# Re-partitioning the GRU gate accumulators across PSUM banks, with new tensor-engine waits in the recurrent loop

A Trainium2 kernel in raw Bass, reviewed for correctness before it was run.

## The reference

~~~python
import numpy as np
import jax
import jax.numpy as jnp
def _softmax(x, axis=-1):
    return jax.nn.softmax(x, axis=axis)
def _gelu(x):
    return jax.nn.gelu(x, approximate=True)
def _silu(x):
    return jax.nn.silu(x)
def _sigmoid(x):
    return jax.nn.sigmoid(x)
def _layernorm(x, axis=-1, eps=1e-05):
    m = jnp.mean(x, axis=axis, keepdims=True)
    v = jnp.var(x, axis=axis, keepdims=True)
    return (x - m) / jnp.sqrt(v + eps)
def _scatter_add(tgt, idx, src, axis=0):
    return tgt.at[idx].add(src)
def _segment_sum(src, seg, n):
    return jax.ops.segment_sum(src, seg, n)
kernel_name = 'mk_cond_resid_d2_seqx_r8_415984'
def setup_inputs(seed: int=0):
    np.random.seed(seed)
    _w = jnp.asarray
    def _rec_inputs():
        import jax
        import jax.numpy as jnp
        _rk = jax.random.key(seed)
        x = -1.394e-06 + 0.9999 * jax.random.normal(jax.random.fold_in(_rk, 1), (32, 32, 256), jnp.float32)
        _lenS = 32 - jax.random.randint(jax.random.fold_in(_rk, 7), (32,), 0, max(1, 32 // 4) + 1, jnp.int32)
        _lenS2 = 32 - jax.random.randint(jax.random.fold_in(_rk, 8), (32,), 0, max(1, 32 // 4) + 1, jnp.int32)
        cond_2048 = -0.00499425 + 1.0058 * jax.random.normal(jax.random.fold_in(_rk, 11), (32, 256), jnp.float32)
        return (x, cond_2048)
    x, cond_2048 = _rec_inputs()
    def _L0_cond_setup():
        import jax, jax.numpy as jnp
        import numpy as np
        B, T, D = (16, 128, 256)
        key = jax.random.key(seed)
        k0, k1, k2, k3 = jax.random.split(key, 4)
        scale = 1.0 / np.sqrt(D)
        return {'initial_state': jax.random.normal(k0, (B, D), jnp.float32), 'inputs': jax.random.normal(k1, (B, T, D), jnp.float32), 'W_ih': jax.random.normal(k2, (D, 3 * D), jnp.float32) * scale, 'W_hh': jax.random.normal(k3, (D, 3 * D), jnp.float32) * scale, 'b_ih': jnp.zeros((3 * D,), jnp.float32), 'b_hh': jnp.zeros((3 * D,), jnp.float32)}
    _L0_cond_all = _L0_cond_setup()
    _L0_cond_in = {k: v for k, v in _L0_cond_all.items() if k in ('W_ih', 'W_hh', 'b_ih', 'b_hh')}
    del _L0_cond_all
    def _L1_cond_setup():
        import jax, jax.numpy as jnp
        import numpy as np
        HEADS = 16
        EPS = 1e-06
        def _rms_norm(x, g):
            xf = x.astype(jnp.float32)
            y = xf * jax.lax.rsqrt(jnp.mean(xf * xf, axis=-1, keepdims=True) + EPS)
            return y.astype(x.dtype) * g
        key = jax.random.key(seed)
        ks = jax.random.split(key, 6)
        b, n, dim, emb_dim = (4, 256, 256, 256)
        d_head = dim // HEADS
        return {'x': jax.random.normal(ks[0], (b, n, dim), jnp.float32), 'emb': jax.random.normal(ks[1], (b, 1, emb_dim), jnp.float32), 'W_emb': jax.random.normal(ks[2], (emb_dim, 2 * dim), jnp.float32) * emb_dim ** (-0.5), 'b_emb': jnp.zeros((2 * dim,), jnp.float32), 'g_norm': jnp.ones((dim,), jnp.float32), 'W_qkv': jax.random.normal(ks[3], (dim, 3 * dim), jnp.float32) * dim ** (-0.5), 'g_q': jnp.ones((d_head,), jnp.float32), 'g_k': jnp.ones((d_head,), jnp.float32), 'W_out': jax.random.normal(ks[4], (dim, dim), jnp.float32) * dim ** (-0.5)}
    _L1_cond_all = _L1_cond_setup()
    _L1_cond_in = {k: v for k, v in _L1_cond_all.items() if k in ('W_emb', 'b_emb', 'g_norm', 'W_qkv', 'g_q', 'g_k', 'W_out')}
    del _L1_cond_all
    return {'x': x, 'cond_2048': cond_2048, 'L0_cond_W_ih': _L0_cond_in['W_ih'], 'L0_cond_W_hh': _L0_cond_in['W_hh'], 'L0_cond_b_ih': _L0_cond_in['b_ih'], 'L0_cond_b_hh': _L0_cond_in['b_hh'], 'L1_cond_W_emb': _L1_cond_in['W_emb'], 'L1_cond_b_emb': _L1_cond_in['b_emb'], 'L1_cond_g_norm': _L1_cond_in['g_norm'], 'L1_cond_W_qkv': _L1_cond_in['W_qkv'], 'L1_cond_g_q': _L1_cond_in['g_q'], 'L1_cond_g_k': _L1_cond_in['g_k'], 'L1_cond_W_out': _L1_cond_in['W_out']}
def reference(x, cond_2048, L0_cond_W_ih, L0_cond_W_hh, L0_cond_b_ih, L0_cond_b_hh, L1_cond_W_emb, L1_cond_b_emb, L1_cond_g_norm, L1_cond_W_qkv, L1_cond_g_q, L1_cond_g_k, L1_cond_W_out):
    import jax
    import jax.numpy as jnp
    def _L0_cond_ref(initial_state, inputs, W_ih, W_hh, b_ih, b_hh):
        import jax, jax.numpy as jnp
        import numpy as np
        B, T, D = (16, 128, 256)
        def cell(h, x):
            gi = x @ W_ih + b_ih
            gh = h @ W_hh + b_hh
            i_r, i_z, i_n = jnp.split(gi, 3, axis=-1)
            h_r, h_z, h_n = jnp.split(gh, 3, axis=-1)
            r = jax.nn.sigmoid(i_r + h_r)
            z = jax.nn.sigmoid(i_z + h_z)
            n = jnp.tanh(i_n + r * h_n)
            h_new = (1.0 - z) * n + z * h
            return (h_new, h_new)
        xs = jnp.swapaxes(inputs, 0, 1)
        _, hs = jax.lax.scan(cell, initial_state, xs)
        return jnp.swapaxes(hs, 0, 1)
    def _L1_cond_ref(x, emb, W_emb, b_emb, g_norm, W_qkv, g_q, g_k, W_out):
        import jax, jax.numpy as jnp
        import numpy as np
        HEADS = 16
        EPS = 1e-06
        def _rms_norm(x, g):
            xf = x.astype(jnp.float32)
            y = xf * jax.lax.rsqrt(jnp.mean(xf * xf, axis=-1, keepdims=True) + EPS)
            return y.astype(x.dtype) * g
        b, n, dim = x.shape
        h = HEADS
        d = dim // h
        scale_shift = emb @ W_emb + b_emb
        scale, shift = jnp.split(scale_shift, 2, axis=-1)
        xn = _rms_norm(x, g_norm) * (1.0 + scale) + shift
        qkv = xn @ W_qkv
        qkv = qkv.reshape(b, n, 3, h, d)
        q, k, v = jnp.moveaxis(qkv, 2, 0)
        q = jnp.swapaxes(q, 1, 2)
        k = jnp.swapaxes(k, 1, 2)
        v = jnp.swapaxes(v, 1, 2)
        q = _rms_norm(q, g_q)
        k = _rms_norm(k, g_k)
        logits = jnp.einsum('bhqd,bhkd->bhqk', q, k) * d ** (-0.5)
        attn = jax.nn.softmax(logits, axis=-1)
        o = jnp.einsum('bhqk,bhkd->bhqd', attn, v)
        o = jnp.swapaxes(o, 1, 2).reshape(b, n, dim)
        return o + o @ W_out
    x = x + _L0_cond_ref(cond_2048, x, L0_cond_W_ih, L0_cond_W_hh, L0_cond_b_ih, L0_cond_b_hh)
    x = x + _L1_cond_ref(x, cond_2048[:, None, :], L1_cond_W_emb, L1_cond_b_emb, L1_cond_g_norm, L1_cond_W_qkv, L1_cond_g_q, L1_cond_g_k, L1_cond_W_out)
    return x
_drawn_inputs = setup_inputs
def setup_inputs(seed=0):
    import zlib
    import numpy as np
    out = dict(_drawn_inputs(seed))
    spreads = {'L0_cond_b_ih': (0.0, 0.1),
     'L0_cond_b_hh': (0.0, 0.1),
     'L1_cond_b_emb': (0.0, 0.1),
     'L1_cond_g_norm': (1.0, 0.2),
     'L1_cond_g_q': (1.0, 0.2),
     'L1_cond_g_k': (1.0, 0.582)}
    factors = {}
    for name, (base, spread) in spreads.items():
        noise = np.random.default_rng([zlib.crc32(name.encode()), seed]).standard_normal(out[name].shape)
        drawn = base * np.exp(spread * noise) if base else spread * noise
        out[name] = jnp.asarray(drawn.astype(out[name].dtype))
    for name, factor in factors.items():
        out[name] = (out[name] * factor).astype(out[name].dtype)
    return out
~~~

## The kernel before

This version failed with a data race:

~~~text
PsumBankConflict: PSUM bank conflict (core 0): Activation READ(bank0) and the earlier PE WRITE(bank0) both use PSUM bank 0, partitions 0-31, and nothing orders them: the earlier instruction is PE instruction #49 and engine Activation is only synchronized with PE instructions through #44. Two engines may not access one 2048-byte PSUM bank within the same 32-partition quadrant at the same time, reads included and whether or not their bytes overlap (here partitions 0-31 on PE and 0-127 on Activation): the bank is one single-ported RAM per partition and the hardware does not arbitrate. On trn2 the NEFF runs to completion and NRT reports TRAINIUM_NC_ERROR_TYPE_PSUM_COLLISION (NRT_EXEC_COMPLETED_WITH_ERR, code 1004), a colliding read can return corrupted data and a colliding Activation or DVE write is mostly dropped; measured for every pairing of a PE write, an Activation read or write and a DVE read or write in one block, clean across quadrants and across banks. Order the two with a semaphore wait, or put them on different banks. (neuron-cc's scheduler fences such pairs, in a pass concourse does not run; Tile serializes the accesses to each PSUM bank.)
Prior Instruction I-2019 :  PE Matmult out=[dt.float32@bank0_set+64:[[512, 32], [1, 64]]] in=[dt.float32@Whh_set+1280:[[1536, 128], [1, 64]], dt.float32@hT_set+32:[[128, 128], [1, 32]]] start_tensor_calc=False stop_tensor_calc=True tile_size=(128, 32) tile_position=(0, 0) 
[cut]
~~~

~~~python
from contextlib import ExitStack
import concourse.bass as bass
from concourse import mybir
F32 = mybir.dt.float32
BF16 = mybir.dt.bfloat16
ALU = mybir.AluOpType
ACT = mybir.ActivationFunctionType
AX = mybir.AxisListType
P = 128
B, T, D = 32, 32, 256
J = 4
C = D // J
A = D // P
G = 4
HEADS, DH = 16, 16
NT = B * T // P
BT = P // T
HC = P // DH
NB = 4
LAG_T, LAG_S, LAG_PV, LAG_Y = NB, NB + 1, NT, NT + 1
VW = BT * DH + BT
EPS = 1e-6
EMB_STEP = 3
WARM = 12
def batch(k):
    return slice(NB * k, NB * k + NB)
def build(nc, x, cond, w_ih, w_hh, b_ih, b_hh, w_emb, b_emb, g_norm, w_qkv, g_q, g_k, w_out, out, x1_dram):
    with ExitStack() as ctx:
        def sb(name, shape, dt=F32):
            return ctx.enter_context(nc.sbuf_tensor(name, shape, dt))
        def sem(name):
            return ctx.enter_context(nc.semaphore(name))
        X = sb("X", [P, T, C])
        Wih = sb("Wih", [P, A, 3 * D])
        Whh = sb("Whh", [P, A, 3 * D])
        Wemb = sb("Wemb", [P, A, 2 * D])
        Wqkv = sb("Wqkv", [P, A, 3 * D])
        Wout = sb("Wout", [P, A, D])
        bih = sb("bih", [1, 3 * D])
        bhh = sb("bhh", [1, 3 * D])
        bemb_jb = sb("bemb_jb", [P, 2, C])
        gnorm_jb = sb("gnorm_jb", [P, C])
        gq_p = sb("gq_p", [P, 1])
        gk_p = sb("gk_p", [P, 1])
        ident = sb("ident", [P, P])
        same_b = sb("same_b", [P, P])
        head_mask = sb("head_mask", [P, HC])
        ones3 = sb("ones3", [P, 32], BF16)
        bias3 = sb("bias3", [P, 4, D], BF16)
        bsum = sb("bsum", [1, 4, D])
        bhi = sb("bhi", [1, 4, D], BF16)
        blo = sb("blo", [1, 4, D])
        bmid = sb("bmid", [1, 4, D], BF16)
        warm = sb("warm", [P, 512])
        H = sb("H", [P, T + 1, C])
        hT = sb("hT", [P, 2, A, 32])
        condT = sb("condT", [P, A, 32])
        xT = sb("xT", [P, 2, A, 32])
        r_sb = sb("r_sb", [P, C])
        z_sb = sb("z_sb", [P, C])
        n_sb = sb("n_sb", [P, C])
        rh = sb("rh", [P, C])
        zh = sb("zh", [P, C])
        u_sb = sb("u_sb", [P, C])
        X1 = sb("X1", [P, T, C])
        sq_junk = sb("sq_junk", [P, 2, C])
        ssq = sb("ssq", [P, T])
        ms = sb("ms", [P, T])
        half = sb("half", [P, T])
        rms = sb("rms", [P, T])
        gain = sb("gain", [P, C])
        shift = sb("shift", [P, C])
        y0 = sb("y0", [P, C])
        y = sb("y", [P, C])
        yT = sb("yT", [P, A, B, T])
        x1tok = sb("x1tok", [P, NT, D])
        sq = sb("sq", [P, 2 * D])
        qk = sb("qk", [P, NT, 2 * D])
        qkss = sb("qkss", [P, NT, 2 * HEADS])
        qkms = sb("qkms", [P, NT, 2 * HEADS])
        qkinv = sb("qkinv", [P, NT, 2 * HEADS])
        qkr = sb("qkr", [P, NT, 2 * HEADS])
        qkn = sb("qkn", [P, 2, 2 * D])
        qT = sb("qT", [P, 2, A, P])
        kT = sb("kT", [P, A, P])
        kblk = sb("kblk", [P, 2, A, HC, P])
        vblk = sb("vblk", [P, 3, HEADS, VW])
        mx = sb("mx", [P, HEADS])
        sm = sb("sm", [P, 3, HEADS, T])
        ex = sb("ex", [P, HEADS * T])
        pT = sb("pT", [P, 2, HEADS * T])
        rden = sb("rden", [P, 4, BT])
        on = sb("on", [P, BT, 2, 2, DH])
        oT = sb("oT", [P, 2, A, BT, T])
        fin = sb("fin", [P, 2, D])
        banks = [ctx.enter_context(nc.psum_tensor(f"bank{i}", [P, 512], F32)) for i in range(8)]
        psA = [banks[0][:, 0:3 * C], banks[1][:, 0:3 * C]]
        psZ = [banks[2][:, 0:C], banks[3][:, 0:C]]
        npre = banks[4][:, 0:C]
        psE = banks[7][:, 0:2 * C]
        psR = banks[6][:, 0:T]
        psQK = [banks[4], banks[5]]
        psV = banks[6]
        psT = banks[7]
        psS = [banks[0], banks[1]]
        psO = banks[2]
        psY = banks[3]
        d_cond, d_whh, d_wih, d_bias = sem("d_cond"), sem("d_whh"), sem("d_wih"), sem("d_bias")
        d_x = [sem(f"d_x{i}") for i in range(3)]
        d_emb, d_qkv, d_out_w, d_gqk = sem("d_emb"), sem("d_qkv"), sem("d_out_w"), sem("d_gqk")
        d_x1st, d_x1ld = sem("d_x1st"), sem("d_x1ld")
        d_res = [sem("d_res0"), sem("d_res1")]
        c_warm, c_condT = sem("c_warm"), sem("c_condT")
        c_same, c_ident, c_mask, c_ones3, c_bias = (sem(s) for s in ("c_same", "c_ident", "c_mask", "c_ones3", "c_bias"))
        c_gk, c_wout, c_v = sem("c_gk"), sem("c_wout"), sem("c_v")
        p_r, p_hn, p_Z = sem("p_r"), sem("p_hn"), sem("p_Z")
        a_r, a_z, a_n = sem("a_r"), sem("a_z"), sem("a_n")
        v_rh, v_npre, v_zh, v_u, v_h, v_hT, v_xT = (sem(s) for s in (
            "v_rh", "v_npre", "v_zh", "v_u", "v_h", "v_hT", "v_xT"))
        v_x1, a_ss, p_ss, v_ms, g_half, g_rms, v_y0, v_y, v_yT = (sem(s) for s in (
            "v_x1", "a_ss", "p_ss", "v_ms", "g_half", "g_rms", "v_y0", "v_y", "v_yT"))
        p_E, v_gs = sem("p_E"), sem("v_gs")
        p_qk, p_v, p_t, p_s, p_o, p_y = (sem(s) for s in ("p_qk", "p_v", "p_t", "p_s", "p_o", "p_y"))
        a_sq, a_qk, a_rr, a_q, a_k, a_kb, a_v, a_e = (sem(s) for s in (
            "a_sq", "a_qk", "a_rr", "a_q", "a_k", "a_kb", "a_v", "a_e"))
        v_ms2, v_inv, v_ss, v_qkn, v_kb, v_mx, v_sm, v_pT, v_rd, v_on, v_oT, v_fin = (sem(s) for s in (
            "v_ms2", "v_inv", "v_ss", "v_qkn", "v_kb", "v_mx", "v_sm", "v_pT", "v_rd", "v_on", "v_oT", "v_fin"))
        x_jb = x.rearrange("b t (j c) -> j b t c", j=J)
        x1_jb = x1_dram.rearrange("b t (j c) -> j b t c", j=J)
        cond_jb = cond.rearrange("b (j c) -> j b c", j=J)
        x1_tok = x1_dram.rearrange("(n b) t d -> (b t) n d", n=NT)
        out_tok = out.rearrange("(n b) t d -> n (b t) d", n=NT)
        def rows_T(w):
            return w.rearrange("(j a i) n -> a j i n", a=A, i=32)
        XCUT = [0, 4, 12, T]
        block = ctx.enter_context(nc.Block())
        @block.sync
        def _(sp):
            for j in range(J):
                sp.dma_start(H[32 * j:32 * j + 32, 0, :], cond_jb[j]).then_inc(d_cond, 16)
            for a in range(A):
                sp.dma_start(Whh[:, a, :], rows_T(w_hh)[a]).then_inc(d_whh, 16)
            for a in range(A):
                sp.dma_start(Wemb[:, a, :], rows_T(w_emb)[a]).then_inc(d_emb, 16)
            for j in range(J):
                jb = slice(32 * j, 32 * j + 32)
                sp.dma_start(gnorm_jb[jb, :], g_norm.rearrange("(j o c) -> j o c", j=J, o=1)[j].broadcast_to([32, C])).then_inc(d_emb, 16)
                sp.dma_start(bemb_jb[jb, :, :],
                             b_emb.rearrange("(s j o c) -> j o s c", j=J, s=2, o=1)[j].broadcast_to([32, 2, C])).then_inc(d_emb, 16)
            for a in range(A):
                sp.dma_start(Wqkv[:, a, :], rows_T(w_qkv)[a]).then_inc(d_qkv, 16)
                sp.dma_start(Wout[:, a, :], w_out[P * a:P * a + P, :]).then_inc(d_out_w, 16)
            for h in range(HC):
                sp.dma_start(gq_p[DH * h:DH * h + DH, :], g_q.rearrange("(d o) -> d o", o=1)).then_inc(d_gqk, 16)
                sp.dma_start(gk_p[DH * h:DH * h + DH, :], g_k.rearrange("(d o) -> d o", o=1)).then_inc(d_gqk, 16)
            for q in range(T // 8):
                sp.wait_ge(v_x1, 8 * q + 8)
                for j in range(J):
                    sp.dma_start(x1_jb[j][:, 8 * q:8 * q + 8, :], X1[32 * j:32 * j + 32, 8 * q:8 * q + 8, :]).then_inc(d_x1st, 16)
            sp.wait_ge(d_x1st, 16 * J * (T // 8))
            sp.dma_start(x1tok[:, :, :], x1_tok).then_inc(d_x1ld, 16)
            for n in range(NT):
                sp.wait_ge(v_fin, n + 1)
                sp.dma_start(out_tok[n], fin[:, n % 2, :]).then_inc(d_res[n % 2], 16)
            for k in range(2):
                sp.wait_ge(d_res[k], 16 * (NT // 2))
        @block.gpsimd
        def _(pool):
            pool.memset(ones3[:, :], 0.0).then_inc(c_ones3, 1)
            pool.wait_ge(c_ones3, 1)
            for r in range(3):
                pool.memset(ones3[32 * r:32 * r + 1, :], 1.0).then_inc(c_ones3, 1)
                pool.wait_ge(c_ones3, 2 + r)
            pool.memset(half[:, :], -0.5).then_inc(g_half, 1)
            pool.wait_ge(g_half, 1)
            pool.memset(same_b[:, :], 0.0).then_inc(c_same, 1)
            for k in range(J):
                pool.wait_ge(c_same, 1 + k)
                v = same_b[:, :].rearrange("p (j b) -> p j b", j=J)
                pool.affine_select(out=v, in_=v, compare_op=ALU.not_equal, fill=1.0, base=-32 * k,
                                   pattern=[[0, J], [-1, 32]], channel_multiplier=1).then_inc(c_same, 1)
            pool.wait_ge(c_same, 1 + J)
            pool.memset(ident[:, :], 0.0).then_inc(c_ident, 1)
            pool.wait_ge(c_ident, 1)
            pool.affine_select(out=ident[:, :], in_=ident[:, :], compare_op=ALU.not_equal, fill=1.0, base=0,
                               pattern=[[-1, P]], channel_multiplier=1).then_inc(c_ident, 1)
            pool.wait_ge(c_ident, 2)
            pool.memset(head_mask[:, :], 1.0).then_inc(c_mask, 1)
            pool.wait_ge(c_mask, 1)
            pool.affine_select(out=head_mask[:, :], in_=head_mask[:, :], compare_op=ALU.is_ge, fill=0.0, base=0,
                               pattern=[[-DH, HC]], channel_multiplier=1).then_inc(c_mask, 1)
            pool.wait_ge(c_mask, 2)
            pool.affine_select(out=head_mask[:, :], in_=head_mask[:, :], compare_op=ALU.is_ge, fill=0.0, base=DH - 1,
                               pattern=[[DH, HC]], channel_multiplier=-1).then_inc(c_mask, 1)
            pool.wait_ge(c_mask, 3)
            for k in range(3):
                pool.memset(vblk[:, k, :, :], 0.0).then_inc(c_v, 1)
                pool.wait_ge(c_v, k + 1)
            for b in range(BT):
                for k in range(3):
                    pool.memset(vblk[32 * b:32 * b + 32, k, :, BT * DH + b:BT * DH + b + 1], 1.0).then_inc(c_v, 1)
            pool.wait_ge(c_v, 3 + 3 * BT)
            for q in range(T // G):
                pool.wait_ge(v_ms, q + 1)
                pool.tensor_tensor(rms[:, G * q:G * q + G], ms[:, G * q:G * q + G], half[:, G * q:G * q + G],
                                   ALU.pow).then_inc(g_rms, 1)
        @block.scalar
        def _(act):
            act.dma_start(bih[:, :], b_ih.rearrange("(o n) -> o n", o=1)).then_inc(d_bias, 16)
            act.dma_start(bhh[:, :], b_hh.rearrange("(o n) -> o n", o=1)).then_inc(d_bias, 16)
            for part in range(3):
                for j in range(J):
                    s = slice(XCUT[part], XCUT[part + 1])
                    act.dma_start(X[32 * j:32 * j + 32, s, :], x_jb[j][:, s, :]).then_inc(d_x[part], 16)
                if part == 0:
                    for a in range(A):
                        act.dma_start(Wih[:, a, :], rows_T(w_ih)[a]).then_inc(d_wih, 16)
            def sum_squares(t):
                act.wait_ge(v_x1, t + 1)
                if t >= 2:
                    act.wait_ge(a_ss, t - 1)
                act.activation(sq_junk[:, t % 2, :], X1[:, t, :], ACT.Square, accum_out=ssq[:, t:t + 1]).then_inc(a_ss, 1)
            for t in range(T):
                act.wait_ge(p_r, t + 1)
                if t >= 1:
                    act.wait_ge(v_rh, t)
                act.activation(r_sb[:, :], psA[t % 2][:, 0:C], ACT.Sigmoid).then_inc(a_r, 1)
                act.wait_ge(p_Z, t + 1)
                if t >= 1:
                    act.wait_ge(v_u, t)
                act.activation(z_sb[:, :], psZ[t % 2], ACT.Sigmoid).then_inc(a_z, 1)
                act.wait_ge(v_npre, t + 1)
                if t >= 1:
                    act.wait_ge(v_u, t)
                act.activation(n_sb[:, :], npre, ACT.Tanh).then_inc(a_n, 1)
                if t >= 1:
                    sum_squares(t - 1)
            sum_squares(T - 1)
            def squares(n):
                act.wait_ge(p_qk, n + 1)
                if n >= 1:
                    act.wait_ge(v_ss, n)
                act.activation(sq[:, :], psQK[n % 2][:, :], ACT.Square).then_inc(a_sq, 1)
                act.activation(qk[:, n, :], psQK[n % 2][:, :], ACT.Copy).then_inc(a_qk, 1)
            def roots(k):
                act.wait_ge(v_inv, k + 1)
                act.activation(qkr[:, batch(k), :], qkinv[:, batch(k), :], ACT.Sqrt).then_inc(a_rr, 1)
            def v_operand(n):
                act.wait_ge(p_v, n + 1)
                act.wait_ge(c_v, 3 + 3 * BT)
                if n >= 3:
                    act.wait_ge(p_o, n - 2)
                for b in range(BT):
                    rows = slice(32 * b, 32 * b + 32)
                    act.activation(vblk[rows, n % 3, :, DH * b:DH * b + DH],
                                   psV[rows, 0:D].rearrange("p (h d) -> p h d", d=DH), ACT.Copy).then_inc(a_v, 1)
            def qk_T(n):
                act.wait_ge(p_t, n + 1)
                act.wait_ge(c_gk, 2)
                if n >= 2:
                    act.wait_ge(p_s, n - 1)
                if n >= 1:
                    act.wait_ge(v_kb, n)
                act.activation(kT[:, :, :], psT[:, 2 * P:4 * P].rearrange("p (a t) -> p a t", a=A), ACT.Copy).then_inc(a_k, 1)
                act.activation(qT[:, n % 2, :, :], psT[:, 0:2 * P].rearrange("p (a t) -> p a t", a=A), ACT.Copy,
                               scale=gq_p[:, 0:1]).then_inc(a_q, 1)
                act.wait_ge(a_k, n + 1)
                for h in range(HC // 2):
                    act.activation(kblk[:, n % 2, :, h, :], kT[:, :, :], ACT.Copy,
                                   scale=head_mask[:, h:h + 1]).then_inc(a_kb, 1)
            def exps(n):
                act.wait_ge(v_sm, n + 1)
                if n >= 1:
                    act.wait_ge(v_pT, n)
                act.activation(ex[:, :], sm[:, n % 3, :, :].rearrange("p h k -> p (h k)"), ACT.Exp).then_inc(a_e, 1)
            for i in range(NT + LAG_PV + 1):
                if i < NT:
                    squares(i)
                if i % NB == NB - 1 and i < NT:
                    roots(i // NB)
                if 0 <= i - LAG_PV < NT:
                    exps(i - LAG_PV)
                if 0 <= i - LAG_T < NT:
                    qk_T(i - LAG_T)
                if 0 <= i - LAG_S < NT:
                    v_operand(i - LAG_S)
        @block.vector
        def _(dve):
            dve.memset(warm[:, :], 0.0).then_inc(c_warm, 1)
            dve.wait_ge(d_bias, 32)
            dve.tensor_tensor(bsum[:, 0, :], bih[:, 0:D], bhh[:, 0:D], ALU.add).then_inc(c_bias, 1)
            dve.tensor_tensor(bsum[:, 3, :], bih[:, D:2 * D], bhh[:, D:2 * D], ALU.add).then_inc(c_bias, 1)
            dve.tensor_copy(bsum[:, 1, :], bhh[:, 2 * D:3 * D]).then_inc(c_bias, 1)
            dve.tensor_copy(bsum[:, 2, :], bih[:, 2 * D:3 * D]).then_inc(c_bias, 1)
            dve.wait_ge(c_bias, 4)
            dve.tensor_copy(bhi[:, :, :], bsum[:, :, :]).then_inc(c_bias, 1)
            dve.wait_ge(c_bias, 5)
            dve.tensor_tensor(blo[:, :, :], bsum[:, :, :], bhi[:, :, :], ALU.subtract).then_inc(c_bias, 1)
            dve.wait_ge(c_bias, 6)
            dve.tensor_copy(bmid[:, :, :], blo[:, :, :]).then_inc(c_bias, 1)
            dve.memset(bias3[:, :, :], 0.0).then_inc(c_bias, 1)
            dve.wait_ge(c_bias, 8)
            dve.tensor_copy(bias3[0:1, :, :], bhi[:, :, :]).then_inc(c_bias, 1)
            dve.tensor_copy(bias3[32:33, :, :], bmid[:, :, :]).then_inc(c_bias, 1)
            dve.tensor_tensor(bias3[64:65, :, :], blo[:, :, :], bmid[:, :, :], ALU.subtract).then_inc(c_bias, 1)
            def part_of(t):
                return 0 if t < XCUT[1] else 1 if t < XCUT[2] else 2
            def x_transpose(t):
                dve.wait_ge(d_x[part_of(t)], 16 * J)
                if t >= 2:
                    dve.wait_ge(p_Z, t - 1)
                dve.transpose(xT[:, t % 2, :, :].rearrange("p a b -> p (a b)"), X[:, t, :]).then_inc(v_xT, 1)
            dve.wait_ge(d_cond, 16 * J)
            dve.transpose(hT[:, 0, :, :].rearrange("p a b -> p (a b)"), H[:, 0, :]).then_inc(v_hT, 1)
            dve.transpose(condT[:, :, :].rearrange("p a b -> p (a b)"), H[:, 0, :]).then_inc(c_condT, 1)
            x_transpose(0)
            x_transpose(1)
            def residual(t):
                dve.wait_ge(v_h, t + 1)
                dve.tensor_tensor(X1[:, t, :], X[:, t, :], H[:, t + 1, :], ALU.add).then_inc(v_x1, 1)
            def mean_square(q):
                dve.wait_ge(p_ss, q + 1)
                dve.tensor_scalar(ms[:, G * q:G * q + G], psR[:, G * q:G * q + G], 1.0 / D, EPS,
                                  ALU.mult, ALU.add).then_inc(v_ms, 1)
            def norm(t):
                dve.wait_ge(g_rms, t // G + 1)
                dve.wait_ge(v_x1, t + 1)
                dve.wait_ge(v_gs, 3)
                dve.scalar_tensor_tensor(out=y0[:, :], in0=X1[:, t, :], scalar=rms[:, t:t + 1], in1=gain[:, :],
                                         op0=ALU.mult, op1=ALU.mult).then_inc(v_y0, 1)
                dve.wait_ge(v_y0, t + 1)
                dve.tensor_tensor(y[:, :], y0[:, :], shift[:, :], ALU.add).then_inc(v_y, 1)
                dve.wait_ge(v_y, t + 1)
                dve.transpose(yT[:, :, :, t], y[:, :]).then_inc(v_yT, 1)
            def conditioning():
                dve.wait_ge(d_emb, 16 * (A + 2 * J))
                dve.wait_ge(p_E, 1)
                dve.scalar_tensor_tensor(out=gain[:, :], in0=psE[:, 0:C], scalar=1.0, in1=bemb_jb[:, 0, :],
                                         op0=ALU.add, op1=ALU.add).then_inc(v_gs, 1)
                dve.tensor_tensor(shift[:, :], psE[:, C:2 * C], bemb_jb[:, 1, :], ALU.add).then_inc(v_gs, 1)
                dve.wait_ge(v_gs, 1)
                dve.tensor_tensor(gain[:, :], gain[:, :], gnorm_jb[:, :], ALU.mult).then_inc(v_gs, 1)
            LAG = G + 2
            for t in range(T):
                h_new = H[:, t + 1, :]
                dve.wait_ge(a_r, t + 1)
                dve.wait_ge(p_hn, t + 1)
                dve.tensor_tensor(rh[:, :], psA[t % 2][:, C:2 * C], r_sb[:, :], ALU.mult).then_inc(v_rh, 1)
                dve.wait_ge(v_rh, t + 1)
                dve.tensor_tensor(npre, psA[t % 2][:, 2 * C:3 * C], rh[:, :], ALU.add).then_inc(v_npre, 1)
                dve.wait_ge(a_z, t + 1)
                dve.tensor_tensor(zh[:, :], z_sb[:, :], H[:, t, :], ALU.mult).then_inc(v_zh, 1)
                dve.wait_ge(a_n, t + 1)
                dve.scalar_tensor_tensor(out=u_sb[:, :], in0=z_sb[:, :], scalar=1.0, in1=n_sb[:, :],
                                         op0=ALU.subtract, op1=ALU.mult).then_inc(v_u, 1)
                dve.wait_ge(v_u, t + 1)
                dve.tensor_tensor(h_new, zh[:, :], u_sb[:, :], ALU.subtract).then_inc(v_h, 1)
                dve.wait_ge(v_h, t + 1)
                if t < T - 1:
                    dve.transpose(hT[:, (t + 1) % 2, :, :].rearrange("p a b -> p (a b)"), h_new).then_inc(v_hT, 1)
                residual(t)
                if t + 2 < T:
                    x_transpose(t + 2)
                if t == EMB_STEP:
                    conditioning()
                if t % G == 1 and t > G:
                    mean_square(t // G - 1)
                if t >= LAG + 1:
                    norm(t - LAG - 1)
            mean_square(T // G - 1)
            for t in range(T - LAG - 1, T):
                norm(t)
            dve.wait_ge(d_gqk, 16 * 2 * HC)
            dve.wait_ge(c_mask, 3)
            dve.wait_ge(c_ident, 2)
            dve.tensor_scalar(gq_p[:, :], gq_p[:, :], DH ** -0.5, None, ALU.mult).then_inc(c_gk, 1)
            dve.tensor_scalar(head_mask[:, :], head_mask[:, :], gk_p[:, 0:1], None, ALU.mult).then_inc(c_gk, 1)
            dve.wait_ge(d_out_w, 16 * A)
            for a in range(A):
                dve.tensor_tensor(Wout[:, a, P * a:P * a + P], Wout[:, a, P * a:P * a + P], ident[:, :],
                                  ALU.add).then_inc(c_wout, 1)
            def qk_sums(n):
                dve.wait_ge(a_sq, n + 1)
                dve.tensor_reduce(qkss[:, n, :], sq[:, :].rearrange("p (h d) -> p h d", d=DH), AX.X, ALU.add).then_inc(v_ss, 1)
            def inverses(k):
                dve.wait_ge(v_ss, NB * k + NB)
                dve.tensor_scalar(qkms[:, batch(k), :], qkss[:, batch(k), :], 1.0 / DH, EPS, ALU.mult, ALU.add).then_inc(v_ms2, 1)
                dve.wait_ge(v_ms2, k + 1)
                dve.reciprocal(qkinv[:, batch(k), :], qkms[:, batch(k), :]).then_inc(v_inv, 1)
            def qk_scale(n):
                dve.wait_ge(a_rr, n // NB + 1)
                dve.wait_ge(a_qk, n + 1)
                if n >= 2:
                    dve.wait_ge(p_t, n - 1)
                dve.tensor_tensor(qkn[:, n % 2, :].rearrange("p (h d) -> p h d", d=DH),
                                  qk[:, n, :].rearrange("p (h d) -> p h d", d=DH),
                                  qkr[:, n, :].unsqueeze(2).broadcast_to([P, 2 * HEADS, DH]), ALU.mult).then_inc(v_qkn, 1)
            def k_blocks(n):
                dve.wait_ge(a_k, n + 1)
                dve.wait_ge(c_gk, 2)
                if n >= 2:
                    dve.wait_ge(p_s, n - 1)
                for h in range(HC // 2, HC):
                    last = dve.tensor_scalar(kblk[:, n % 2, :, h, :], kT[:, :, :], head_mask[:, h:h + 1], None, ALU.mult)
                last.then_inc(v_kb, 1)
            def softmax_shift(n):
                S = psS[n % 2][:, :].rearrange("p (h k) -> p h k", k=T)
                dve.wait_ge(p_s, n + 1)
                dve.tensor_reduce(mx[:, :], S, AX.X, ALU.max).then_inc(v_mx, 1)
                dve.wait_ge(v_mx, n + 1)
                if n >= 3:
                    dve.wait_ge(a_e, n - 2)
                dve.tensor_tensor(sm[:, n % 3, :, :], S, mx[:, :].unsqueeze(2).broadcast_to([P, HEADS, T]),
                                  ALU.subtract).then_inc(v_sm, 1)
            def p_transpose(n):
                dve.wait_ge(a_e, n + 1)
                if n >= 2:
                    dve.wait_ge(p_o, n - 1)
                dve.transpose(pT[:, n % 2, :], ex[:, :]).then_inc(v_pT, 1)
            def o_norm(n):
                O = psO[:, 0:4 * VW].rearrange("p (c w) -> p c w", w=VW)
                dve.wait_ge(p_o, n + 1)
                dve.reciprocal(rden[:, :, :], O[:, :, BT * DH:VW]).then_inc(v_rd, 1)
                dve.wait_ge(v_rd, n + 1)
                for s in range(4):
                    last = dve.tensor_tensor(on[:, :, s // 2, s % 2, :],
                                             O[:, s, 0:BT * DH].rearrange("p (b d) -> p b d", d=DH),
                                             rden[:, s, :].unsqueeze(2).broadcast_to([P, BT, DH]), ALU.mult)
                last.then_inc(v_on, 1)
                dve.wait_ge(v_on, n + 1)
                if n >= 2:
                    dve.wait_ge(p_y, n - 1)
                for a in range(A):
                    last = dve.transpose(oT[:, n % 2, a, :, :],
                                         on[:, :, a, :, :].rearrange("p b s d -> p b (s d)"))
                last.then_inc(v_oT, 1)
            def last_residual(n):
                dve.wait_ge(p_y, n + 1)
                dve.wait_ge(d_x1ld, 16)
                if n >= 2:
                    dve.wait_ge(d_res[n % 2], 16 * (n // 2))
                dve.tensor_tensor(fin[:, n % 2, :], psY[:, 0:D], x1tok[:, n, :], ALU.add).then_inc(v_fin, 1)
            for i in range(NT + LAG_Y + 1):
                if i < NT:
                    qk_sums(i)
                if i % NB == NB - 1 and i < NT:
                    inverses(i // NB)
                if 0 <= i - LAG_S < NT:
                    softmax_shift(i - LAG_S)
                if 0 <= i - LAG_T + 1 < NT:
                    qk_scale(i - LAG_T + 1)
                if 0 <= i - LAG_T < NT:
                    k_blocks(i - LAG_T)
                if 0 <= i - LAG_PV < NT:
                    p_transpose(i - LAG_PV)
                if 0 <= i - LAG_PV - 1 < NT:
                    o_norm(i - LAG_PV - 1)
                if 0 <= i - LAG_Y < NT:
                    last_residual(i - LAG_Y)
        @block.tensor
        def _(pe):
            def gate(out_ps, cols, stationary, w, sl, start, stop):
                for j in range(J):
                    rows = slice(32 * j, 32 * j + 32)
                    last = pe.matmul(out_ps[rows, cols], stationary, w[:, sl[0], sl[1], C * j:C * j + C],
                                     start=start, stop=stop, skip_group_check=True)
                return last
            wih = Wih[:, :, :].rearrange("p a (g n) -> p a g n", g=3)
            whh = Whh[:, :, :].rearrange("p a (g n) -> p a g n", g=3)
            wemb = Wemb[:, :, :].rearrange("p a (g n) -> p a g n", g=2)
            def x_gates(t):
                pa, pz = psA[t % 2], psZ[t % 2]
                for j in range(J):
                    rows = slice(32 * j, 32 * j + 32)
                    pe.matmul(pa[rows, :].rearrange("p (g c) -> p g c", g=3), ones3[:, :], bias3[:, 0:3, C * j:C * j + C],
                              start=True, stop=False, skip_group_check=True)
                for j in range(J):
                    rows = slice(32 * j, 32 * j + 32)
                    pe.matmul(pz[rows, :], ones3[:, :], bias3[:, 3, C * j:C * j + C],
                              start=True, stop=False, skip_group_check=True)
                pe.wait_ge(v_xT, t + 1)
                for a in range(A):
                    for j in range(J):
                        rows = slice(32 * j, 32 * j + 32)
                        pe.matmul(pa[rows, :].rearrange("p (g c) -> p g c", g=3)[:, 0::2, :], xT[:, t % 2, a, :],
                                  wih[:, a, 0::2, C * j:C * j + C], start=False, stop=False, skip_group_check=True)
                for a in range(A):
                    for j in range(J):
                        rows = slice(32 * j, 32 * j + 32)
                        pe.matmul(pz[rows, :], xT[:, t % 2, a, :], wih[:, a, 1, C * j:C * j + C],
                                  start=False, stop=False, skip_group_check=True)
            def h_gates(t):
                pa, pz = psA[t % 2], psZ[t % 2]
                pe.wait_ge(v_hT, t + 1)
                for ps, gate, done in ((pa[:, 0:C], 0, p_r), (pa[:, C:2 * C], 2, p_hn), (pz, 1, p_Z)):
                    for a in range(A):
                        for j in range(J):
                            rows = slice(32 * j, 32 * j + 32)
                            last = pe.matmul(ps[rows, :], hT[:, t % 2, a, :], whh[:, a, gate, C * j:C * j + C],
                                             start=False, stop=(a == A - 1), skip_group_check=True)
                    last.then_inc(done, 1)
            pe.wait_ge(c_warm, 1)
            for k in range(WARM):
                pe.matmul(psY[:, :], warm[:, 0:P], warm[:, :], start=True, stop=True, skip_group_check=True)
            pe.wait_ge(c_ones3, 4)
            pe.wait_ge(c_bias, 11)
            pe.wait_ge(d_wih, 16 * A)
            x_gates(0)
            pe.wait_ge(d_whh, 16 * A)
            for t in range(T):
                h_gates(t)
                if t == EMB_STEP:
                    pe.wait_ge(c_condT, 1)
                    pe.wait_ge(d_emb, 16 * (A + 2 * J))
                    for a in range(A):
                        for j in range(J):
                            rows = slice(32 * j, 32 * j + 32)
                            last = pe.matmul(psE[rows, :].rearrange("p (g c) -> p g c", g=2), condT[:, a, :],
                                             wemb[:, a, :, C * j:C * j + C], start=(a == 0), stop=(a == A - 1),
                                             skip_group_check=True)
                    last.then_inc(p_E, 1)
                if t + 1 < T:
                    if t >= 1:
                        pe.wait_ge(a_z, t)
                        pe.wait_ge(v_npre, t)
                    x_gates(t + 1)
                if t % G == 0 and t > 0:
                    q = t // G - 1
                    if q == 0:
                        pe.wait_ge(c_same, 1 + J)
                    pe.wait_ge(a_ss, G * q + G)
                    if q >= 1:
                        pe.wait_ge(v_ms, q)
                    pe.matmul(psR[:, G * q:G * q + G], same_b[:, :], ssq[:, G * q:G * q + G],
                              start=True, stop=True, skip_group_check=True).then_inc(p_ss, 1)
            q = T // G - 1
            pe.wait_ge(a_ss, T)
            pe.wait_ge(v_ms, q)
            pe.matmul(psR[:, G * q:G * q + G], same_b[:, :], ssq[:, G * q:G * q + G],
                      start=True, stop=True, skip_group_check=True).then_inc(p_ss, 1)
            def project(n):
                if n == 0:
                    pe.wait_ge(d_qkv, 16 * A)
                    pe.wait_ge(v_yT, T)
                if n >= 2:
                    pe.wait_ge(a_qk, n - 1)
                for a in range(A):
                    toks = yT[:, a, BT * n:BT * n + BT, :].rearrange("p b t -> p (b t)")
                    last = pe.matmul(psQK[n % 2][:, :], toks, Wqkv[:, a, 0:2 * D], start=(a == 0), stop=(a == A - 1))
                last.then_inc(p_qk, 1)
            def project_v(n):
                if n >= 1:
                    pe.wait_ge(a_v, BT * n)
                for a in range(A):
                    toks = yT[:, a, BT * n:BT * n + BT, :].rearrange("p b t -> p (b t)")
                    last = pe.matmul(psV[:, 0:D], toks, Wqkv[:, a, 2 * D:3 * D], start=(a == 0), stop=(a == A - 1))
                last.then_inc(p_v, 1)
            def transposes(n):
                pe.wait_ge(v_qkn, n + 1)
                if n >= 1:
                    pe.wait_ge(a_q, n)
                for c in range(4):
                    last = pe.transpose(psT[:, P * c:P * c + P], qkn[:, n % 2, P * c:P * c + P], ident[:, :])
                last.then_inc(p_t, 1)
            def scores(n):
                pe.wait_ge(a_q, n + 1)
                pe.wait_ge(a_kb, (HC // 2) * (n + 1))
                pe.wait_ge(v_kb, n + 1)
                if n >= 2:
                    pe.wait_ge(v_sm, n - 1)
                for a in range(A):
                    for b in range(BT):
                        cols = slice(32 * b, 32 * b + 32)
                        last = pe.matmul(psS[n % 2][cols, D * a:D * a + D].rearrange("p (h k) -> p h k", k=T),
                                         qT[:, n % 2, a, cols], kblk[:, n % 2, a, :, cols], start=True, stop=True)
                last.then_inc(p_s, 1)
            def attend(n):
                pe.wait_ge(v_pT, n + 1)
                pe.wait_ge(a_v, BT * (n + 1))
                if n >= 1:
                    pe.wait_ge(v_on, n)
                for cs in range(4):
                    for g in range(4):
                        h = 8 * (cs // 2) + 2 * g + cs % 2
                        last = pe.matmul(psO[32 * g:32 * g + 32, VW * cs:VW * cs + VW], pT[:, n % 2, T * h:T * h + T],
                                         vblk[:, n % 3, h, :], start=True, stop=True)
                last.then_inc(p_o, 1)
            def out_project(n):
                pe.wait_ge(v_oT, n + 1)
                pe.wait_ge(c_wout, A)
                if n >= 1:
                    pe.wait_ge(v_fin, n)
                for a in range(A):
                    last = pe.matmul(psY[:, 0:D], oT[:, n % 2, a, :, :].rearrange("p b t -> p (b t)"), Wout[:, a, :],
                                     start=(a == 0), stop=(a == A - 1))
                last.then_inc(p_y, 1)
            pe.wait_ge(c_ident, 2)
            for i in range(NT + LAG_Y + 1):
                if i < NT:
                    project(i)
                if 0 <= i - LAG_S < NT:
                    scores(i - LAG_S)
                    project_v(i - LAG_S)
                if 0 <= i - LAG_T < NT:
                    transposes(i - LAG_T)
                if 0 <= i - LAG_PV < NT:
                    attend(i - LAG_PV)
                if 0 <= i - LAG_Y < NT:
                    out_project(i - LAG_Y)
_INS = ["x", "cond_2048", "L0_cond_W_ih", "L0_cond_W_hh", "L0_cond_b_ih", "L0_cond_b_hh", "L1_cond_W_emb",
        "L1_cond_b_emb", "L1_cond_g_norm", "L1_cond_W_qkv", "L1_cond_g_q", "L1_cond_g_k", "L1_cond_W_out"]
def kernel(**inputs):
    import numpy as _np
    import concourse.bacc as _bacc
    from concourse import mybir as _mybir
    from concourse.bass_utils import run_bass_kernel_spmd as _run
    nc = _bacc.Bacc("TRN2", target_bir_lowering=False, num_devices=1)
    arrays, args = {}, []
    for name in _INS:
        a = _np.ascontiguousarray(inputs[name])
        arrays[f"in_{name}_dram"] = a
        args.append(nc.dram_tensor(f"in_{name}_dram", a.shape, _mybir.dt.from_np(a.dtype), kind="ExternalInput").ap())
    args.append(nc.dram_tensor("out_0_dram", (B, T, D), F32, kind="ExternalOutput").ap())
    args.append(nc.dram_tensor("x1_scratch", (B, T, D), F32, kind="Internal").ap())
    build(nc, *args)
    r = _run(nc, [arrays], core_ids=[0])
    return r.results[0]["out_0_dram"]
~~~

## The change

The recurrent phase now gives each early reader its own PSUM bank. The reset gate and the input half of the candidate share a double-buffered bank pair, the hidden half of the candidate takes bank 2, and the update gate takes bank 3. The sigmoid of the reset gate can then read its bank while the tensor engine goes on with the other two gates. The waits move into `x_gates`, so each bank is refilled only after its own reader has finished, and the bias rows are reordered to suit the new grouping.

~~~diff
--- before.py
+++ after.py
@@ -93,13 +93,14 @@
         on = sb("on", [P, BT, 2, 2, DH])
         oT = sb("oT", [P, 2, A, BT, T])
         fin = sb("fin", [P, 2, D])
         banks = [ctx.enter_context(nc.psum_tensor(f"bank{i}", [P, 512], F32)) for i in range(8)]
-        psA = [banks[0][:, 0:3 * C], banks[1][:, 0:3 * C]]
-        psZ = [banks[2][:, 0:C], banks[3][:, 0:C]]
+        psR = [banks[0][:, 0:2 * C], banks[1][:, 0:2 * C]]
+        psN = banks[2][:, 0:C]
+        psZ = banks[3][:, 0:C]
         npre = banks[4][:, 0:C]
         psE = banks[7][:, 0:2 * C]
-        psR = banks[6][:, 0:T]
+        psM = banks[6][:, 0:T]
         psQK = [banks[4], banks[5]]
         psV = banks[6]
         psT = banks[7]
         psS = [banks[0], banks[1]]
@@ -223,13 +224,13 @@
             for t in range(T):
                 act.wait_ge(p_r, t + 1)
                 if t >= 1:
                     act.wait_ge(v_rh, t)
-                act.activation(r_sb[:, :], psA[t % 2][:, 0:C], ACT.Sigmoid).then_inc(a_r, 1)
+                act.activation(r_sb[:, :], psR[t % 2][:, 0:C], ACT.Sigmoid).then_inc(a_r, 1)
                 act.wait_ge(p_Z, t + 1)
                 if t >= 1:
                     act.wait_ge(v_u, t)
-                act.activation(z_sb[:, :], psZ[t % 2], ACT.Sigmoid).then_inc(a_z, 1)
+                act.activation(z_sb[:, :], psZ, ACT.Sigmoid).then_inc(a_z, 1)
                 act.wait_ge(v_npre, t + 1)
                 if t >= 1:
                     act.wait_ge(v_u, t)
                 act.activation(n_sb[:, :], npre, ACT.Tanh).then_inc(a_n, 1)
@@ -289,10 +290,10 @@
             dve.memset(warm[:, :], 0.0).then_inc(c_warm, 1)
             dve.wait_ge(d_bias, 32)
             dve.tensor_tensor(bsum[:, 0, :], bih[:, 0:D], bhh[:, 0:D], ALU.add).then_inc(c_bias, 1)
             dve.tensor_tensor(bsum[:, 3, :], bih[:, D:2 * D], bhh[:, D:2 * D], ALU.add).then_inc(c_bias, 1)
-            dve.tensor_copy(bsum[:, 1, :], bhh[:, 2 * D:3 * D]).then_inc(c_bias, 1)
-            dve.tensor_copy(bsum[:, 2, :], bih[:, 2 * D:3 * D]).then_inc(c_bias, 1)
+            dve.tensor_copy(bsum[:, 2, :], bhh[:, 2 * D:3 * D]).then_inc(c_bias, 1)
+            dve.tensor_copy(bsum[:, 1, :], bih[:, 2 * D:3 * D]).then_inc(c_bias, 1)
             dve.wait_ge(c_bias, 4)
             dve.tensor_copy(bhi[:, :, :], bsum[:, :, :]).then_inc(c_bias, 1)
             dve.wait_ge(c_bias, 5)
             dve.tensor_tensor(blo[:, :, :], bsum[:, :, :], bhi[:, :, :], ALU.subtract).then_inc(c_bias, 1)
@@ -319,9 +320,9 @@
                 dve.wait_ge(v_h, t + 1)
                 dve.tensor_tensor(X1[:, t, :], X[:, t, :], H[:, t + 1, :], ALU.add).then_inc(v_x1, 1)
             def mean_square(q):
                 dve.wait_ge(p_ss, q + 1)
-                dve.tensor_scalar(ms[:, G * q:G * q + G], psR[:, G * q:G * q + G], 1.0 / D, EPS,
+                dve.tensor_scalar(ms[:, G * q:G * q + G], psM[:, G * q:G * q + G], 1.0 / D, EPS,
                                   ALU.mult, ALU.add).then_inc(v_ms, 1)
             def norm(t):
                 dve.wait_ge(g_rms, t // G + 1)
                 dve.wait_ge(v_x1, t + 1)
@@ -344,11 +345,11 @@
             for t in range(T):
                 h_new = H[:, t + 1, :]
                 dve.wait_ge(a_r, t + 1)
                 dve.wait_ge(p_hn, t + 1)
-                dve.tensor_tensor(rh[:, :], psA[t % 2][:, C:2 * C], r_sb[:, :], ALU.mult).then_inc(v_rh, 1)
+                dve.tensor_tensor(rh[:, :], psN, r_sb[:, :], ALU.mult).then_inc(v_rh, 1)
                 dve.wait_ge(v_rh, t + 1)
-                dve.tensor_tensor(npre, psA[t % 2][:, 2 * C:3 * C], rh[:, :], ALU.add).then_inc(v_npre, 1)
+                dve.tensor_tensor(npre, psR[t % 2][:, C:2 * C], rh[:, :], ALU.add).then_inc(v_npre, 1)
                 dve.wait_ge(a_z, t + 1)
                 dve.tensor_tensor(zh[:, :], z_sb[:, :], H[:, t, :], ALU.mult).then_inc(v_zh, 1)
                 dve.wait_ge(a_n, t + 1)
                 dve.scalar_tensor_tensor(out=u_sb[:, :], in0=z_sb[:, :], scalar=1.0, in1=n_sb[:, :],
@@ -458,42 +459,38 @@
                 if 0 <= i - LAG_Y < NT:
                     last_residual(i - LAG_Y)
         @block.tensor
         def _(pe):
-            def gate(out_ps, cols, stationary, w, sl, start, stop):
-                for j in range(J):
-                    rows = slice(32 * j, 32 * j + 32)
-                    last = pe.matmul(out_ps[rows, cols], stationary, w[:, sl[0], sl[1], C * j:C * j + C],
-                                     start=start, stop=stop, skip_group_check=True)
-                return last
             wih = Wih[:, :, :].rearrange("p a (g n) -> p a g n", g=3)
             whh = Whh[:, :, :].rearrange("p a (g n) -> p a g n", g=3)
             wemb = Wemb[:, :, :].rearrange("p a (g n) -> p a g n", g=2)
             def x_gates(t):
-                pa, pz = psA[t % 2], psZ[t % 2]
-                for j in range(J):
-                    rows = slice(32 * j, 32 * j + 32)
-                    pe.matmul(pa[rows, :].rearrange("p (g c) -> p g c", g=3), ones3[:, :], bias3[:, 0:3, C * j:C * j + C],
-                              start=True, stop=False, skip_group_check=True)
-                for j in range(J):
-                    rows = slice(32 * j, 32 * j + 32)
-                    pe.matmul(pz[rows, :], ones3[:, :], bias3[:, 3, C * j:C * j + C],
-                              start=True, stop=False, skip_group_check=True)
-                pe.wait_ge(v_xT, t + 1)
-                for a in range(A):
+                def bias(ps, first, count):
                     for j in range(J):
                         rows = slice(32 * j, 32 * j + 32)
-                        pe.matmul(pa[rows, :].rearrange("p (g c) -> p g c", g=3)[:, 0::2, :], xT[:, t % 2, a, :],
-                                  wih[:, a, 0::2, C * j:C * j + C], start=False, stop=False, skip_group_check=True)
-                for a in range(A):
-                    for j in range(J):
-                        rows = slice(32 * j, 32 * j + 32)
-                        pe.matmul(pz[rows, :], xT[:, t % 2, a, :], wih[:, a, 1, C * j:C * j + C],
-                                  start=False, stop=False, skip_group_check=True)
+                        pe.matmul(ps[rows, :].rearrange("p (g c) -> p g c", g=count), ones3[:, :],
+                                  bias3[:, first:first + count, C * j:C * j + C], start=True, stop=False,
+                                  skip_group_check=True)
+                def products(ps, gates):
+                    for a in range(A):
+                        for j in range(J):
+                            rows = slice(32 * j, 32 * j + 32)
+                            pe.matmul(ps[rows, :].rearrange("p (g c) -> p g c", c=C), xT[:, t % 2, a, :],
+                                      wih[:, a, gates, C * j:C * j + C], start=False, stop=False, skip_group_check=True)
+                pe.wait_ge(v_xT, t + 1)
+                if t >= 2:
+                    pe.wait_ge(v_npre, t - 1)
+                bias(psR[t % 2], 0, 2)
+                products(psR[t % 2], slice(0, 3, 2))
+                if t >= 1:
+                    pe.wait_ge(v_rh, t)
+                    pe.wait_ge(a_z, t)
+                bias(psN, 2, 1)
+                bias(psZ, 3, 1)
+                products(psZ, slice(1, 2))
             def h_gates(t):
-                pa, pz = psA[t % 2], psZ[t % 2]
                 pe.wait_ge(v_hT, t + 1)
-                for ps, gate, done in ((pa[:, 0:C], 0, p_r), (pa[:, C:2 * C], 2, p_hn), (pz, 1, p_Z)):
+                for ps, gate, done in ((psR[t % 2][:, 0:C], 0, p_r), (psN, 2, p_hn), (psZ, 1, p_Z)):
                     for a in range(A):
                         for j in range(J):
                             rows = slice(32 * j, 32 * j + 32)
                             last = pe.matmul(ps[rows, :], hT[:, t % 2, a, :], whh[:, a, gate, C * j:C * j + C],
@@ -519,25 +516,22 @@
                                              wemb[:, a, :, C * j:C * j + C], start=(a == 0), stop=(a == A - 1),
                                              skip_group_check=True)
                     last.then_inc(p_E, 1)
                 if t + 1 < T:
-                    if t >= 1:
-                        pe.wait_ge(a_z, t)
-                        pe.wait_ge(v_npre, t)
                     x_gates(t + 1)
                 if t % G == 0 and t > 0:
                     q = t // G - 1
                     if q == 0:
                         pe.wait_ge(c_same, 1 + J)
                     pe.wait_ge(a_ss, G * q + G)
                     if q >= 1:
                         pe.wait_ge(v_ms, q)
-                    pe.matmul(psR[:, G * q:G * q + G], same_b[:, :], ssq[:, G * q:G * q + G],
+                    pe.matmul(psM[:, G * q:G * q + G], same_b[:, :], ssq[:, G * q:G * q + G],
                               start=True, stop=True, skip_group_check=True).then_inc(p_ss, 1)
             q = T // G - 1
             pe.wait_ge(a_ss, T)
             pe.wait_ge(v_ms, q)
-            pe.matmul(psR[:, G * q:G * q + G], same_b[:, :], ssq[:, G * q:G * q + G],
+            pe.matmul(psM[:, G * q:G * q + G], same_b[:, :], ssq[:, G * q:G * q + G],
                       start=True, stop=True, skip_group_check=True).then_inc(p_ss, 1)
             def project(n):
                 if n == 0:
                     pe.wait_ge(d_qkv, 16 * A)
~~~

## The check

The check is the build for the chip, then a run in the instruction-level simulator with its race detector on. The run must end, and the outputs must be finite and agree with the reference within bounds. The ways it can end:

A. it passes
B. a data race: two accesses to the same memory (SBUF, PSUM or DRAM) that nothing orders, a PSUM bank conflict among them
C. a semaphore race: a wait that different increments can meet, or an increment or clear that is not ordered with a wait and can change what the wait sees
D. deadlock or hang: instructions wait on each other for ever, whether the build finds the cycle, the simulator stops, or the run times out
E. NaN or inf turns up in an output or on the way
F. wrong values: finite, but they differ from the reference by more than the check allows
G. a read of memory that was never written or still holds another tile's data, or an access out of bounds
H. the build refuses the kernel: no space, an operand or instruction that the hardware rules do not allow, or a check of the builder such as low-precision accumulation
I. the chip stops the program with an error

## The review, before the run

**The reported conflict.** The old failure was ACT reading r in bank 0 while PE wrote h_n into the same bank. Now h_n goes to `psN` (bank 2) and z to `psZ` (bank 3). After `p_r`, PE leaves bank t%2 alone until `x_gates(t+2)`.

**Banks 0/1 (`psR`).**
- PE writes bias, the x products and the h product for r.
- ACT reads columns 0:C after `p_r`. DVE reads C:2C after `a_r` and `p_hn`, so the ACT and DVE reads are ordered too.
- The refill `x_gates(t+2)` waits `v_npre >= t+1`. That follows `v_rh` and `a_r` of step t, so both readers are done.

**Bank 2 (`psN`).** DVE reads it in `rh(t)`. `x_gates(t+1)` waits `pe.wait_ge(v_rh, t)` with its own t, which is count t+1 for that read. Safe.

**Bank 3 (`psZ`, now single).** ACT reads it after `p_Z`, and the refill waits `a_z` at count t+1. The warm-up writes to `psY` in the same bank are also PE's.

**Bank 4 (`npre`).** DVE writes and ACT reads. The next write comes after DVE waited `a_n` in the previous step.

**Banks 6 and 7.** Each `psM` write waits `v_ms >= q`, and the read waits `p_ss`. `psE` is ordered by `p_E`.

**Accumulation bits.** The PSUM page of the Trainium skill says a starting matmul clears the bits of its whole bank over the quadrants it writes. Each bank and quadrant gets one bias matmul with `start=True`, and everything after uses `start=False`. No second group opens in the same bank. The i_n columns never receive `stop=True`, but that page gives the last flag no effect, and `skip_group_check=True` is set.

**Layout.** `bsum` slots are now r, i_n, h_n, z. `bias(psR, 0, 2)` takes r and i_n, `bias(psN, 2, 1)` takes the hidden bias, and `bias(psZ, 3, 1)` takes z. `slice(0, 3, 2)` picks gates 0 and 2, giving [128, 2, 64] against a [32, 2, 64] output. The one-gate forms are [128, 1, 64] against [32, 1, 64]. `rh` and `npre` each take one PSUM input.

**Deadlock in the loop.** PE in iteration t now waits for `v_rh` and `a_z` of step t.
- Those need `h_gates(t)`, already issued, and `v_u >= t` from DVE step t-1.
- DVE step t-1 needs at most `p_Z >= t`, or `p_ss` from an earlier PE iteration.
- `conditioning()` at step 3 waits `p_E`, which PE issues before `x_gates(4)`.
- At t=4, `psM` waits `a_ss >= 4`, which comes after tanh(4) and needs nothing later from PE. No cycle.

**SBUF reuse in the loop.** `xT[t%2]` is rewritten after `p_Z >= t-1`, which covers `x_gates(t-2)`. `hT` is rewritten after `p_hn`. `r_sb`, `z_sb` and `n_sb` are guarded by `v_rh` and `v_u`.

**Phase change.** `project(0)` waits `v_yT >= 32`. DVE had by then waited `a_n` 32, so every phase-one PSUM reader is finished.

**Attention phase.** The earlier run stopped at step 0, so this part needs its own trace.
- Banks 4/5 are guarded by `a_qk`, 6 by `a_v`, 7 by `a_q`, 0/1 by `v_sm`, 2 by `v_on` and 3 by `v_fin`.
- At i=8, `v_operand(3)` waits `p_o >= 1`. That chains to `attend(0)`, `p_transpose(0)` and `exps(0)`, and through DVE order to `k_blocks(4)` and `qk_T(4)`, all earlier in ACT order.
- At i=9, `attend(1)` needs `v_pT` 2 and `v_on` 1, both ahead of `last_residual(0)` on DVE.
- `vblk` (three slots), `sm` (three), `kblk`, `qT` and `fin` (two each) all have matching waits.

**DMA counts.** `d_emb` reaches 160, `d_gqk` 256 and `d_x1st` 256. Each `d_res` has one transfer in flight.

**Numerics.** The bias is split into three bf16 parts, everything else is fp32, and softmax subtracts its maximum.

The least trusted place is the trio of waits in `x_gates`, since every bank reuse in the loop hangs on them. Their counts hold for t = 1, 2 and the general step.

Chances: A 0.86, B 0.04, C 0.02, D 0.02, E 0.01, F 0.03, G 0.01, H 0.01, I 0.00.

Forecast: A

## The result

The version passed the check.

## Why

**What the earlier try decides.** It failed with ACT reading bank 0 against a PE write to bank 0, with ACT synchronized only through PE #44. Counting PE instructions: 12 warm-up matmuls, 24 in the old `x_gates(0)` (4+4+8+8) and 8 for r make 44. The eighth r matmul is therefore the one that raises `p_r`. #49 is the fifth h_n matmul of step 0: a=1, j=0, matching the printed weight offset 1280 and column 64. ACT was released by `p_r` while PE went on writing h_n into the bank being read.

**r against h_n.** The h-product loop now writes `(psR[t % 2][:, 0:C], 0, p_r), (psN, 2, p_hn), (psZ, 1, p_Z)`. These are banks t%2, 2 and 3. After `p_r`, PE does not touch bank t%2 until `x_gates(t+2)`. Keeping h_n in `psR` would repeat the old failure.

**Refill of banks 0/1.** `pe.wait_ge(v_npre, t - 1)` stands before `bias(psR[t % 2], 0, 2)`. Count t-1 is the DVE add of step t-2, the last reader of that bank. DVE waited for `a_r` before its `rh`, so the ACT read is finished too. A count of t-2 would name only step t-3. In this loop the reader would still be ordered, because `h_gates(t - 1)` has already waited for `v_hT` at t, which DVE raises after its add of step t-2; the `v_npre` wait restates an order that already holds.

**Refill of banks 2 and 3, now single.** `pe.wait_ge(v_rh, t)` and `pe.wait_ge(a_z, t)` precede `bias(psN, 2, 1)` and `bias(psZ, 3, 1)`. Count t is the read of step t-1. The old `psZ` alternated banks; with one bank, a wait one lower would let PE overwrite z during its sigmoid.

**No cycle.** `h_gates(t)` stands before `x_gates(t + 1)` in PE order. The `v_rh` and `a_z` counts that `x_gates(t + 1)` needs depend, on PE's side, only on matmuls already issued. With the two calls exchanged, PE would wait for results of its own later matmuls.

**Accumulation.** At each fill by the gates, each of banks 0 to 3 gets one `start=True` bias matmul per 32-row strip, then only `start=False`. The PSUM page of the Trainium skill says a starting matmul clears the bits of the whole bank in the quadrants it writes. A second start for the i_n columns after the r products would have made the h matmuls overwrite r's sum. In `psN` no x product is written, which is right: it holds only the hidden half.

**Bias order.** `bsum[:, 2, :]` now takes `bhh` and `bsum[:, 1, :]` takes `bih`. Slot 1 lands beside r in `psR`, outside the multiplication by r. Without the exchange the candidate would be finite but wrong, since the biases are drawn nonzero.

**Not settled.** No run leaves out a single wait, so the slips above are reasoned, not run. The attention phase is the same code as before, and the failed run did not get that far. That it is free of races is shown only by this pass and by reading.

## On a chip

The ScalarE page of the Trainium skill gives sqrt a loose generation budget, while measured errors are far smaller. Any gain in speed from the new bank layout remains not run.

## The review in hindsight

The review was right. The deciding step was to list, for each of banks 0 to 3, the last reader before a refill and to turn the wait into a step number: `v_npre >= t+1` for `x_gates(t+2)`, and `v_rh` and `a_z` at the previous step for `psN` and `psZ`. It then checked the reverse danger, that PE now waits on results of the same step, by placing `h_gates(t)` before those waits. It also followed the exchanged `bsum` slots through to the columns they feed.

Its closing remark that every bank reuse in the loop hangs on the trio of waits in `x_gates` goes too far: the refill of banks 0/1 is already ordered by the `v_hT` wait in `h_gates`, while the refills of banks 2 and 3 do need `v_rh` and `a_z`.

Two places are thinner than the rest. "The earlier run stopped at step 0" is true, but the count of 44 that proves it is not given. The attention buffers are closed by "all have matching waits" without the lines, although that phase had not been exercised by the failed run.

## What to carry to other kernels

When a consumer is released in the middle of a series of matmuls, check that the matmuls still to come write other PSUM banks (or other quadrants), since disjoint columns of one bank are not enough. When a double-buffered bank becomes single, recount every refill wait: it must cover, directly or through a chain of waits, the previous step's reader rather than the one before it. When waits move earlier into the producer, confirm that everything they depend on, on the producer's own side, has already been issued. When accumulators are regrouped, follow the operand slots, bias rows included, to their new columns.
